# A change to a kernel

A Trainium2 kernel in Tile for eight cores. Each change is traced through the code before it is run; then its result is given, and at the end why.

## The inputs

From the reference program:

~~~python
kernel_name = 'mk_adaln_d1_jaxref_r2_8aa7f7'
_drawn_inputs = setup_float32
def setup_float32(seed: int=0):
    np.random.seed(seed)
    _w = jnp.asarray
    def _L0_attn_setup():
        import jax, jax.numpy as jnp
        import numpy as np
        B, S, E, H = (2, 1024, 1024, 16)
        D = E // H
        key = jax.random.key(0)
        ks = jax.random.split(key, 5)
        scale = 0.02
        return {'x': jax.random.normal(ks[0], (B, S, E), dtype=jnp.float32), 'Wq': jax.random.normal(ks[1], (E, E), dtype=jnp.float32) * scale, 'Wk': jax.random.normal(ks[2], (E, E), dtype=jnp.float32) * scale, 'Wv': jax.random.normal(ks[3], (E, E), dtype=jnp.float32) * scale, 'Wo': jax.random.normal(ks[4], (E, E), dtype=jnp.float32) * scale, 'bo': jnp.zeros((E,), dtype=jnp.float32)}
    _L0_attn_in = _L0_attn_setup()
    def _L0_ffn_setup():
        import jax, jax.numpy as jnp
        import numpy as np
        K = 2
        SCALING = 16.0 / 16.0
        key = jax.random.key(0)
        ks = jax.random.split(key, 7)
        B, T, D, O, E, R = (2, 2048, 1024, 1024, 8, 16)
        return {'x': jax.random.normal(ks[0], (B, T, D), dtype=jnp.float32), 'W': jax.random.normal(ks[1], (O, D), dtype=jnp.float32) * (1.0 / np.sqrt(D)), 'b': jax.random.normal(ks[2], (O,), dtype=jnp.float32) * 0.02, 'lora_A': jax.random.normal(ks[3], (E, R, D), dtype=jnp.float32) * (1.0 / np.sqrt(D)), 'lora_B': jax.random.normal(ks[4], (E, O, R), dtype=jnp.float32) * 0.02, 'gate_w': jax.random.normal(ks[5], (E, D), dtype=jnp.float32) * 0.02, 'gate_b': jax.random.normal(ks[6], (E,), dtype=jnp.float32) * 0.02}
    _L0_ffn_in = _L0_ffn_setup()
    _L0_c = _w((lambda *s: np.random.randn(*s).astype(np.float32) * 0.05)(4, 1024))
    _L0_wmod = _w((lambda *s: np.random.randn(*s).astype(np.float32) * 0.05)(1024, 6 * 1024) * 1024 ** (-0.5))
    _d = {'L0_attn_x': _L0_attn_in['x'], 'L0_attn_Wq': _L0_attn_in['Wq'], 'L0_attn_Wk': _L0_attn_in['Wk'], 'L0_attn_Wv': _L0_attn_in['Wv'], 'L0_attn_Wo': _L0_attn_in['Wo'], 'L0_attn_bo': _L0_attn_in['bo'], 'L0_ffn_W': _L0_ffn_in['W'], 'L0_ffn_b': _L0_ffn_in['b'], 'L0_ffn_lora_A': _L0_ffn_in['lora_A'], 'L0_ffn_lora_B': _L0_ffn_in['lora_B'], 'L0_ffn_gate_w': _L0_ffn_in['gate_w'], 'L0_ffn_gate_b': _L0_ffn_in['gate_b'], 'L0_c': _L0_c, 'L0_wmod': _L0_wmod}
    _x0 = _d['L0_attn_x']
    _d['L0_attn_x'] = jax.random.normal(jax.random.fold_in(jax.random.key(0), 1), (4, 1024, 1024), dtype=_x0.dtype)
    del _x0
    return _d
def setup_float32(seed=0):
    import zlib
    import numpy as np
    out = dict(_drawn_inputs(seed))
    spreads = {'L0_attn_bo': (0.0, 1.046)}
    factors = {'L0_attn_Wq': 8.0,
     'L0_attn_Wk': 8.0,
     'L0_attn_Wv': 5.798,
     'L0_attn_Wo': 5.807,
     'L0_ffn_b': 37.982,
     'L0_ffn_lora_A': 4.06,
     'L0_ffn_lora_B': 4.047,
     'L0_ffn_gate_w': 4.643,
     'L0_ffn_gate_b': 43.445}
    for name, (base, spread) in spreads.items():
        noise = np.random.default_rng([zlib.crc32(name.encode()), seed]).standard_normal(out[name].shape)
        drawn = base * np.exp(spread * noise) if base else spread * noise
        out[name] = jnp.asarray(drawn.astype(out[name].dtype))
    for name, factor in factors.items():
        out[name] = (out[name] * factor).astype(out[name].dtype)
    return out
def setup_inputs():
    return {k: jnp.asarray(v).astype(jnp.bfloat16) for k, v in setup_float32(0).items()}
~~~

## The kernel

This version passes the check below. Parts that the changes do not touch are left out, as marked.

~~~python
import concourse.bass as bass
import concourse.tile as tile
from concourse import mybir
from concourse.libnrt import (
    PhysicalAddress,
    TRN2_NUM_CORES_PER_NODE,
    get_dma_mask_from_physical,
    logical_to_physical_core_id,
)
from concourse.kernels.custom_comms.operand import DstId, remote_transfer
BF = mybir.dt.bfloat16
HF = mybir.dt.float16
F32 = mybir.dt.float32
ALU = mybir.AluOpType
ACTF = mybir.ActivationFunctionType
AX = mybir.AxisListType
ENG = mybir.EngineType
GROUPS = [list(range(8))]
BATCH = ("core_a", "core_b")
def input_shard_spec():
    return {
        "L0_attn_x": (BATCH, None, None),
        "L0_attn_Wq": ("hbm", None),
        "L0_attn_Wk": ("hbm", None),
        "L0_attn_Wv": ("hbm", None),
    }
def _arm_addr(arm, rank):
    lg = arm.logical % TRN2_NUM_CORES_PER_NODE
    return logical_to_physical_core_id(
        lg - lg % 8 + rank, arm.node_id_4 & 1, trn_type="TRN2"
    )
def p2p(tc, tcc, plan, idle=None):
    for arm in tc.SwitchCoreId([ENG.Pool], n=2 * TRN2_NUM_CORES_PER_NODE):
        lg = arm.logical % TRN2_NUM_CORES_PER_NODE
# ... lines 35 to 58 left out
def kernel(tc, ins, outs):
# ... lines 60 to 67 left out
    V, S, G, T = nc.vector, nc.scalar, nc.gpsimd, nc.tensor
# ... lines 69 to 71 left out
    def open_pool(p):
        o = p.__enter__()
        stack.append(p)
        managers[id(o)] = p
        return o
    def close_pool(n=1):
        for _ in range(n):
            stack.pop().__exit__(None, None, None)
    P = open_pool(tc.sbuf_pool(name="P", bufs=1))
    S.preload_act_table_set("natural_log_exp_and_others")
    eps_t = P.tile([128, 1], F32, name="eps_t")
    V.memset(eps_t[:], 1e-5)
    one_t = P.tile([128, 1], F32, name="one_t")
    V.memset(one_t[:], 1.0)
    Q = open_pool(tc.sbuf_pool(name="Q", bufs=1))
    H = open_pool(tc.sbuf_pool(name="H", bufs=1))
    A = open_pool(tc.sbuf_pool(name="A", bufs=1))
    psM = open_pool(tc.psum_pool(name="psM", bufs=4))
    psX = open_pool(tc.psum_pool(name="psX", bufs=4))
    def ps_m(shape, dt, name):
        return psM.tile(shape, dt, name=name, tag="mm")
    xall = Q.tile([128, 8, 1024], BF, name="xall", offset=0)
    xh = Q.tile([128, 8, 1024], HF, name="xh", offset=16384)
    c_sb = P.tile([32, 128], BF, name="c_sb")
# ... lines 96 to 98 left out
    for j in range(2):
        wm1.append(P.tile([128, 4, 256], BF, name="wm1", tag="nat", bufs=8))
# ... lines 101 to 104 left out
    def nat(src, name, shape=(128, 1024), pool=None):
        t = (pool or P).tile(list(shape), BF, name=name, tag="nat", bufs=8)
        dmas.append(nc.sync.dma_start(out=t[:], in_=src))
        return t
# ... lines 109 to 111 left out
    def load_weights():
        first = len(dmas)
# ... lines 114 to 120 left out
        for d in dmas[first:]:
            tc.add_manual_dep(
# ... lines 123 to 126 left out
    ident = P.tile([128, 128], BF, name="ident")
    identf = P.tile([128, 128], F32, name="identf")
# ... lines 129 to 134 left out
    identh = P.tile([128, 128], HF, name="identh")
    G.tensor_copy(out=identh[:], in_=identf[:])
    cmask = P.tile([128, 128], F32, name="cmask")
# ... lines 138 to 142 left out
    cmaskT = P.tile([128, 128], F32, name="cmaskT")
# ... lines 144 to 148 left out
    iota8 = P.tile([128, 8], F32, name="iota8")
    for i in range(8):
        G.memset(iota8[:, i : i + 1], float(i))
    sc_e = P.tile([128, 32], F32, name="sc_e")
    sc_c = P.tile([128, 32], F32, name="sc_c")
    scT = P.tile([128, 8, 3, 4], BF, name="scT")
# ... lines 155 to 158 left out
        S.copy(out=sc_c[:], in_=ct_ps[:])
        V.tensor_scalar_add(sc_e[:], sc_e[:], 1.0)
        V.reciprocal(sc_e[:], sc_e[:])
        V.tensor_tensor(out=sc_e[:], in0=sc_e[:], in1=sc_c[:], op=ALU.mult)
# ... lines 163 to 167 left out
    modR1 = P.tile([128, 8, 2], F32, name="modR1")
    modR2 = P.tile([128, 8, 4], F32, name="modR2")
    def modulation(wm, nt, modR, name, psum):
# ... lines 171 to 179 left out
        ms = P.tile([128, nt, 3, 4], F32, name=name + "_s")
        S.copy(out=ms[:], in_=pm[:])
        G.tensor_tensor(out=ms[:, :, 1, :], in0=ms[:, :, 1, :], in1=ms[:, :, 2, :], op=ALU.add)
        mo = P.tile([128, 8, nt], F32, name=name + "_o")
# ... lines 184 to 194 left out
    WqT = H.tile([128, 8, 512], BF, name="WqT")
    WkT = H.tile([128, 8, 512], BF, name="WkT")
    WvT = H.tile([128, 8, 512], BF, name="WvT")
    hT = H.tile([128, 8, 1024], HF, name="hT")
    def transpose_rows(src, dst, o, psum, eng):
        pt = psum([128, 8, 128], BF, "pt")
        for kt in range(8):
            T.transpose(pt[:, kt, :], src[:, kt * 128 : (kt + 1) * 128], ident[:])
        if eng is S:
            S.copy(out=dst[:, :, o * 128 : (o + 1) * 128], in_=pt[:])
        else:
            eng.tensor_copy(out=dst[:, :, o * 128 : (o + 1) * 128], in_=pt[:])
    def rsqrt(o, var):
        S.activation(o, var, ACTF.Ln, bias=eps_t[:, 0:1])
        S.activation(o, o, ACTF.Exp, scale=-0.5)
    def ln_stats(xt, pool):
        st = pool.tile([128, 2, 6], F32, name="st", tag="st", bufs=3)
        for u in range(2):
            V.bn_stats(out=st[:, u, :], in_=xt[:, u * 512 : (u + 1) * 512])
        mv = pool.tile([128, 2], F32, name="mv", tag="mv", bufs=3)
        V.bn_aggr(out=mv[:], in_=st[:])
        rs = pool.tile([128, 1], F32, name="rs", tag="rs", bufs=3)
        rsqrt(rs[:], mv[:, 1:2])
        return mv, rs
    def ln_apply(xt, xn, mv, rs, pool, eng):
        if eng is S:
            nb = pool.tile([128, 1], F32, name="nb", tag="nb", bufs=3)
            V.scalar_tensor_tensor(
                out=nb[:], in0=mv[:, 0:1], scalar=-1.0, in1=rs[:], op0=ALU.mult, op1=ALU.mult
            )
            S.activation(xn, xt, ACTF.Identity, bias=nb[:, 0:1], scale=rs[:, 0:1])
        else:
            eng.tensor_scalar(
                out=xn, in0=xt, scalar1=mv[:, 0:1], scalar2=rs[:, 0:1],
                op0=ALU.subtract, op1=ALU.mult,
            )
    mod1 = None
    sc_a = P.tile([128, 8], F32, name="sc_a")
    def transpose_x(hf, who):
        for e2 in range(4):
            pt = psX.tile([128, 2, 4, 128], HF, name="ptx", tag="x")
            for u in range(2):
                et = e2 * 2 + u
                for i in range(4):
                    T.transpose(
                        pt[:, u, i, :], xh[:, hf * 4 + i, et * 128 : (et + 1) * 128], identh[:]
                    )
            for u in range(2):
                et = e2 * 2 + u
                o_ap = hT[:, et, hf * 512 : (hf + 1) * 512]
                i_ap = pt[:, u, :, :].rearrange("p i t -> p (i t)")
                if who[e2] == "V":
                    V.tensor_scalar(
                        out=o_ap, in0=i_ap, scalar1=sc_a[:, et : et + 1],
                        scalar2=mod1[:, et : et + 1], op0=ALU.mult, op1=ALU.add,
                    )
                else:
                    S.activation(
                        o_ap, i_ap, ACTF.Identity, bias=mod1[:, et : et + 1],
                        scale=sc_a[:, et : et + 1],
                    )
    rs8 = P.tile([128, 8], F32, name="rs8")
    mv8 = P.tile([128, 8, 2], F32, name="mv8")
    def stats_v(i):
        st = P.tile([128, 2, 6], F32, name="st", tag="st", bufs=8)
        for u in range(2):
            V.bn_stats(out=st[:, u, :], in_=xall[:, i, u * 512 : (u + 1) * 512])
        V.bn_aggr(out=mv8[:, i, :], in_=st[:])
    def mean_s(i):
        S.activation(xh[:, i, :], xall[:, i, :], ACTF.Identity, scale=1.0 / 1024, accum_out=mv8[:, i, 0:1])
    def var_s(i):
        sm = P.tile([128, 2], F32, name="sm", tag="sm", bufs=4)
        S.mul(out=sm[:, 0:1], in_=mv8[:, i, 0:1], mul=-1.0)
        S.activation(xh[:, i, :], xall[:, i, :], ACTF.Square, bias=sm[:, 0:1], accum_out=sm[:, 1:2])
        S.mul(out=mv8[:, i, 1:2], in_=sm[:, 1:2], mul=1.0 / 1024)
    def rstd(lo, hi):
        rsqrt(rs8[:, lo:hi], mv8[:, lo:hi, 1])
    nb8 = P.tile([128, 8], F32, name="nb8")
    def apply_g(i):
        G.tensor_scalar(
            out=nb8[:, i : i + 1], in0=mv8[:, i, 0:1], scalar1=rs8[:, i : i + 1], scalar2=-1.0,
            op0=ALU.mult, op1=ALU.mult,
        )
        G.tensor_scalar(
            out=xh[:, i, :], in0=xall[:, i, :], scalar1=rs8[:, i : i + 1], scalar2=nb8[:, i : i + 1],
            op0=ALU.mult, op1=ALU.add,
        )
    def apply_v(i):
        V.tensor_scalar(
            out=xh[:, i, :], in0=xall[:, i, :], scalar1=mv8[:, i, 0:1], scalar2=rs8[:, i : i + 1],
            op0=ALU.subtract, op1=ALU.mult,
        )
    sc_f = P.tile([128, 8], F32, name="sc_f")
    gates = {}
    def mod_late():
        mod2 = modulation(lambda kt: wm2[kt // 2][:, kt % 2, :], 4, modR2, "mod2", ps_m)
        gates["m"] = mod2
    def mod_late_vecs():
        mod2 = gates["m"]
        G.tensor_scalar_add(sc_f[:], mod2[:, 16:24], 1.0)
        for c, name in ((0, "g_a"), (3, "g_f")):
            m = mod2[:, c * 8 : (c + 1) * 8]
            g = P.tile([128, 8], F32, name=name)
            s = P.tile([128, 8], F32, name=name + "s")
            G.tensor_scalar(out=s[:], in0=m, scalar1=0.0, scalar2=2.0, op0=ALU.is_ge, op1=ALU.mult)
            G.tensor_scalar_add(s[:], s[:], -1.0)
            G.tensor_tensor(out=g[:], in0=s[:], in1=m, op=ALU.mult)
            G.tensor_scalar_max(g[:], g[:], 0.25)
            G.tensor_tensor(out=g[:], in0=g[:], in1=s[:], op=ALU.mult)
            gates[name] = g
    Vt = A.tile([128, 8, 8, 65], HF, name="Vt")
    mx = A.tile([128, 4, 2, 8], F32, name="mx")
    ctxT = P.tile([128, 4, 1024], HF, name="ctxT")
    ctxall = P.tile([128, 8, 512], HF, name="ctxall")
    qk2 = {}
    ka_t = [A.tile([65, 2, 1024], HF, name=f"ka{i}") for i in range(3)]
    qa_t = [A.tile([65, 2, 1024], HF, name=f"qa{i}") for i in range(3)]
    clk = {"PE": 0.0, "V": 0.0, "S": 0.0, "G": 0.0}
    ready = {}
    ring, ring_n = [0.0] * 4, [0]
    p1_free = [0.0]
    class Unit:
        def __init__(self, f, pe, post=(), bank=None, need=(), give=None, lat=0.0):
            self.f, self.pe, self.post, self.bank = f, pe, post, bank
            self.need, self.give, self.lat = need, give, lat
        def start(self):
            t = clk["PE"]
            for n in self.need:
                t = max(t, ready.get(n, 1e9))
            if self.bank in ("g", "open"):
                t = max(t, ring[ring_n[0] % 4])
            if self.bank == "p1":
                t = max(t, p1_free[0])
            return t
        def issue(self):
            t = self.start()
            if self.pe:
                clk["PE"] = t + self.pe
            e = t + self.pe
            for eng, d in self.post:
                if eng == "*":
                    eng = pick()
                    d = d if eng == "V" else 1.5 * d
                    self.eng = {"V": V, "S": S}[eng]
                e = clk[eng] = max(clk[eng], e + 0.2) + d
            if self.bank in ("g", "open"):
                slot = ring_n[0] % 4
                ring_n[0] += 1
                ring[slot] = 1e9 if self.bank == "open" else e + 0.1
                if self.bank == "open":
                    open_slot.append(slot)
            elif self.bank == "close":
                ring[open_slot.pop(0)] = e + 0.1
            elif self.bank == "p1":
                p1_free[0] = e + 0.1
            if self.give:
                ready[self.give] = e + self.lat
            self.f(self) if self.post and self.post[0][0] == "*" else self.f()
    open_slot = []
    def pick():
        return "V" if max(clk["V"], clk["PE"]) <= max(clk["S"], clk["PE"]) + 1 else "S"
    def proj_qk(hp):
        res = []
        for n in range(2):
            for nm, WT_, aug in (("q", WqT, qa_t), ("k", WkT, ka_t)):
                st = {}
                def first(nm=nm, WT_=WT_, n=n, st=st):
                    if n == 0:
                        qk2[nm, hp] = A.tile([128, 1024], HF, name=nm + "p", tag=nm + "p", bufs=2)
                    st["ps"] = ps_m([128, 512], F32, "mm")
                    mms(nm, WT_, n, st, 0)
                def mms(nm, WT_, n, st, k0):
                    for kt in range(k0, k0 + 4):
                        T.matmul(
                            st["ps"][:], lhsT=WT_[:, kt, hp * 128 : (hp + 1) * 128],
                            rhs=hT[:, kt, n * 512 : (n + 1) * 512],
                            start=(kt == 0), stop=(kt == 7),
                        )
                def second(nm=nm, WT_=WT_, n=n, st=st, aug=aug):
                    mms(nm, WT_, n, st, 4)
                    t = qk2[nm, hp]
                    sl = t[:, n * 512 : (n + 1) * 512]
                    if nm == "q":
                        S.mul(out=sl, in_=st["ps"][:], mul=0.125)
                    else:
                        S.copy(out=sl, in_=st["ps"][:])
                    if n == 1:
                        for u in range(2):
                            nc.sync.dma_start(
                                out=aug[hp % 3][0:64, u, :], in_=t[u * 64 : (u + 1) * 64, :]
                            )
                g = f"qk{hp}" if n == 1 and nm == "k" else None
                res += [
                    Unit(first, 1.05, bank="open", need=[f"w{hp}"] if hp else []),
                    Unit(second, 1.05, [("S", 0.5)], bank="close", give=g, lat=0.2),
                ]
        return res
    def proj_v():
        res = []
        for i in range(8):
            st = {}
            def mms(k0, i, st):
                for kt in range(k0, k0 + 4):
                    T.matmul(
                        st["ps"][:], lhsT=hT[:, kt, i * 128 : (i + 1) * 128],
                        rhs=WvT[:, kt, :], start=(kt == 0), stop=(kt == 7),
                    )
            def first(i=i, st=st):
                st["ps"] = ps_m([128, 512], F32, "mm")
                mms(0, i, st)
            def second(i=i, st=st):
                mms(4, i, st)
                S.copy(out=Vt[:, i, :, 0:64], in_=st["ps"][:].rearrange("p (h d) -> p h d", h=8))
            res += [
                Unit(first, 1.05, bank="open", need=["wv"]),
                Unit(second, 1.05, [("S", 0.5)], bank="close", give=f"V{i}"),
            ]
        return res
    def pass1(hp):
        def unit(rows):
            q, k = qk2["q", hp], qk2["k", hp]
            ps = psA.tile([128, 2, 1024], F32, name="p1", tag="p1")
            c0, spans = 0, []
            for i in rows:
                n = 128 * (i + 1)
                d = 0
                while d < n:
                    w = min(n - d, 512 - (c0 + d) % 512)
                    for u in range(2):
                        T.matmul(
                            ps[:, u, c0 + d : c0 + d + w],
                            lhsT=q[u * 64 : (u + 1) * 64, i * 128 : (i + 1) * 128],
                            rhs=k[u * 64 : (u + 1) * 64, d : d + w], start=True, stop=True,
                        )
                    d += w
                spans.append((i, c0, c0 + n))
                c0 += n
            for i, a, b in spans:
                dg = ps[:, :, b - 128 : b]
                V.tensor_tensor(
                    out=dg, in0=dg, in1=cmask[:].unsqueeze(1).broadcast_to([128, 2, 128]), op=ALU.add
                )
            for i, a, b in spans:
                V.tensor_reduce(out=mx[:, hp, :, i], in_=ps[:, :, a:b], axis=AX.X, op=ALU.max)
            if rows == (3,):
                neg_max(hp)
        return [
            Unit(
                lambda rows=rows: unit(rows), pe, [("V", dve)], "p1", [f"qk{hp}"],
                f"nm{hp}" if rows == (3,) else None, 0.3,
            )
            for rows, pe, dve in (
                ((7,), 0.8, 2.7), ((6, 0), 0.75, 3.2), ((5, 1), 0.75, 3.2), ((4, 2), 0.75, 3.2), ((3,), 0.5, 1.9)
            )
        ]
    nmbs = {}
    def neg_max(hp):
        nmbs[hp] = A.tile([128, 16], HF, name="nmb", tag="nmb", bufs=2)
        V.tensor_scalar_mul(nmbs[hp][:], mx[:, hp].rearrange("p u i -> p (u i)"), -1.0 / 64)
    def max_rows(hp):
        nmb = nmbs[hp]
        pm = ps_m([16, 128], HF, "pm")
        T.transpose(pm[:], nmb[:], identh[:])
        mr = A.tile([16, 128], HF, name="mr", tag="mr", bufs=2)
        V.tensor_copy(out=mr[:], in_=pm[:])
        for u in range(2):
            nc.sync.dma_start(
                out=qa_t[hp % 3][64:65, u, :].rearrange("o (i t) -> o i t", i=8),
                in_=mr[u * 8 : (u + 1) * 8, :],
            )
    OFF = [1024]
    for j in range(8):
        OFF.append(OFF[-1] + 1024 - 128 * (j + 1))
    PTs, ctxs = {}, {}
    def scores(h):
        hp, u = h // 2, h % 2
        qa, ka = qa_t[hp % 3], ka_t[hp % 3]
        dms = {}
        def diag(j4):
            if j4 == 0:
                PTs[h] = A.tile([128, OFF[8]], BF, name="PT", tag="PT", bufs=2)
            ps = ps_m([128, 512], F32, "p2")
            for jj in range(4):
                sl = slice((j4 * 4 + jj) * 128, (j4 * 4 + jj + 1) * 128)
                T.matmul(
                    ps[:, jj * 128 : (jj + 1) * 128], lhsT=ka[:, u, sl], rhs=qa[:, u, sl],
                    start=True, stop=True,
                )
            dm = dms[j4] = A.tile([128, 4, 128], F32, name="dm", tag="dm", bufs=2)
            dv = dm[:].rearrange("p j t -> p (j t)")
            S.copy(out=dv, in_=ps[:])
            G.tensor_tensor(
                out=dm[:], in0=dm[:], in1=cmaskT[:].unsqueeze(1).broadcast_to([128, 4, 128]), op=ALU.add,
            )
        def diag_exp(j4):
            S.activation(
                PTs[h][:, j4 * 512 : (j4 + 1) * 512], dms[j4][:].rearrange("p j t -> p (j t)"), ACTF.Exp
            )
        def off(b):
            ps = ps_m([128, 512], F32, "p2")
            lo = 1024 + b * 512
            for j in range(8):
                s, e = max(lo, OFF[j]), min(lo + 512, OFF[j + 1])
                if s < e:
                    q0 = 128 * (j + 1) + s - OFF[j]
                    T.matmul(
                        ps[:, s - lo : e - lo], lhsT=ka[:, u, j * 128 : (j + 1) * 128],
                        rhs=qa[:, u, q0 : q0 + e - s], start=True, stop=True,
                    )
            S.activation(PTs[h][:, lo : lo + 512], ps[:], ACTF.Exp)
        need = [f"m{hp}"] + ([f"av{h - 2}"] if h > 1 else [])
        offs = [Unit(lambda b=b: off(b), 0.33, [("S", 0.48)], "g", need, f"pt{h}") for b in range(7)]
        dg = [
            Unit(lambda j=j: diag(j), 0.27, [("S", 0.48), ("G", 1.3)], "g", need, f"dm{h}{j}", 0.2)
            for j in range(2)
        ]
        ex = [
            Unit(lambda j=j: diag_exp(j), 0, [("S", 0.52)], None, [f"dm{h}{j}"], f"pt{h}") for j in range(2)
        ]
        return dg[:1] + offs[:2] + dg[1:] + offs[2:4] + ex[:1] + offs[4:] + ex[1:]
    def values(h):
        hp, u = h // 2, h % 2
        def half_(hf):
            if u == 0 and hf == 0:
                ctxs[hp] = A.tile([128, 8, 128], HF, name="ctx", tag="ctx", bufs=2)
            PT, ctx = PTs[h], ctxs[hp]
            av = ps_m([128, 4, 65], F32, "av")
            for ii in range(4):
                i = hf * 4 + ii
                for j in range(i + 1):
                    o0 = OFF[j] + (i - j - 1) * 128 if j < i else j * 128
                    T.matmul(
                        av[:, ii, :], lhsT=PT[:, o0 : o0 + 128], rhs=Vt[:, j, h, :],
                        start=(j == 0), stop=(j == i),
                    )
            rc = A.tile([128, 4], F32, name="rc", tag="rc", bufs=3)
            V.reciprocal(rc[:], av[:, :, 64])
            V.tensor_tensor(
                out=ctx[:, hf * 4 : hf * 4 + 4, u * 64 : (u + 1) * 64],
                in0=av[:, :, 0:64], in1=rc[:].unsqueeze(2).broadcast_to([128, 4, 64]),
                op=ALU.mult,
            )
        return [
            Unit(lambda: half_(0), 0.35, [("V", 0.6)], "g", [f"pt{h}", "V3"]),
            Unit(lambda: half_(1), 0.9, [("V", 0.6)], "g", [f"pt{h}", "V7"], f"av{h}"),
        ]
    cx = {}
    def open_ctx():
        cx["cm"] = tc.collective(replica_groups=GROUPS, shared_outs=[ctxall[:]], sems=4, stream="ctx")
        cx["cc"] = cx["cm"].__enter__()
    def send_ctx(hp):
        pt = ps_m([128, 8, 128], HF, "ptc")
        for i in range(8):
            T.transpose(pt[:, i, :], ctxs[hp][:, i, :], identh[:])
        V.tensor_copy(out=ctxT[:, hp, :], in_=pt[:].rearrange("p i t -> p (i t)"))
        def plan(rank):
            g = rank % 2
            return [
                (rank - g + d, ctxT[:, hp, d * 512 : (d + 1) * 512], ctxall[:, 4 * g + hp, :], cx["cc"].sems[hp], 8)
                for d in range(2)
            ]
        p2p(tc, cx["cc"], plan)
    def wait_ctx(hp):
        cx["cc"].wait_inc(cx["cc"].sems[hp], 16, acquire=[ctxall[:, hp, :], ctxall[:, 4 + hp, :]])
    def ctx_first():
        for hp in range(3):
            wait_ctx(hp)
        close_pool()
        small["pool"] = open_pool(tc.psum_pool(name="psB", bufs=4, reuse_waits="tile"))
    small, po = {}, {}
    def ps_b(shape, dt, name):
        return small["pool"].tile(shape, dt, name=name, tag="z")
    def out_a(t, hf, kts):
        if kts[0] == 0:
            po[t, hf] = (ps_b if t < 2 else ps_m)([128, 512], F32, "po")
        ps = po[t, hf]
        ks = [g * 4 + hp for hp in kts for g in range(2)]
        for n, kt in enumerate(ks):
            T.matmul(
                ps[:], lhsT=ctxall[:, kt, t * 128 : (t + 1) * 128],
                rhs=late["WoT"][:, kt, hf * 512 : (hf + 1) * 512],
                start=(kts[0] == 0 and n == 0), stop=(kts[-1] == 3 and n == len(ks) - 1),
            )
    lns = {}
    def add_a(t):
        sm = F.tile([128, 4], F32, name="sms", tag="sms", bufs=4)
        for hf in range(2):
            sl = x1[:, t, hf * 512 : (hf + 1) * 512]
            V.scalar_tensor_tensor(
                out=sl, in0=po[t, hf][:], scalar=1.0, in1=sl, op0=ALU.mult, op1=ALU.add,
                accum_out=sm[:, hf : hf + 1],
            )
        V.tensor_scalar(
            out=sm[:, 2:3], in0=sm[:, 0:1], scalar1=sm[:, 1:2], scalar2=-1.0 / 1024, op0=ALU.add, op1=ALU.mult
        )
        lns[t] = sm
    def rstd_a(t):
        sm = lns[t]
        sq = F.tile([128, 1024], HF, name="sq", tag="sq", bufs=2)
        S.activation(sq[:], x1[:, t, :], ACTF.Square, bias=sm[:, 2:3], accum_out=sm[:, 3:4])
        S.activation(sm[:, 3:4], sm[:, 3:4], ACTF.Ln, scale=1.0 / 1024, bias=eps_t[:, 0:1])
        S.activation(sm[:, 3:4], sm[:, 3:4], ACTF.Exp, scale=-0.5)
    late = {}
    def ones():
        G.memset(Vt[:, :, :, 64:65], 1.0)
        for t in ka_t:
            G.memset(t[64:65, :, :], 64.0)
    def open_late():
        late["WoT"] = Q.tile([128, 8, 1024], BF, name="WoT", offset=0)
        late["WT"] = Q.tile([128, 8, 1024], BF, name="WT", offset=16384)
    AT = P.tile([128, 8, 136], BF, name="AT")
    lBT = P.tile([128, 1024], BF, name="lBT")
    gbb = P.tile([128, 2, 1024], F32, name="gbb")
    bcf = P.tile([128, 2, 8], F32, name="bcf")
    bch = P.tile([128, 2, 2, 8], BF, name="bch")
    gbc = P.tile([128, 8], F32, name="gbc")
    x1 = P.tile([128, 4, 1024], F32, name="x1")
    def bias_a(u):
        brow = P.tile([8, 128], BF, name="brow", tag="brow", bufs=2)
        nc.sync.dma_start(out=brow[:], in_=(bo, bf)[u][:].rearrange("(k p) -> k p", p=128))
        pb = ps_m([128, 8], BF, "pb")
        T.transpose(pb[:], brow[:], ident[0:8, 0:8])
        V.tensor_tensor(out=bcf[:, u, :], in0=pb[:], in1=(gates["g_a"], gates["g_f"])[u][:], op=ALU.mult)
        G.tensor_copy(out=bch[:, u, 0, :], in_=bcf[:, u, :])
        G.tensor_tensor(out=bch[:, u, 1, :], in0=bcf[:, u, :], in1=bch[:, u, 0, :], op=ALU.subtract)
    def bias_b(u, hf):
        pr = ps_m([128, 512], F32, "pr")
        for k4 in range(4):
            kt = hf * 4 + k4
            for w in range(2):
                T.matmul(
                    pr[:, k4 * 128 : (k4 + 1) * 128],
                    lhsT=bch[:, u, w, kt : kt + 1].broadcast_to([128, 128]),
                    rhs=ident[:], start=(w == 0), stop=(w == 1),
                )
        S.copy(out=gbb[:, u, hf * 512 : (hf + 1) * 512], in_=pr[:])
    def x1_prep(t):
        G.tensor_tensor(out=x1[:, t, :], in0=rows["x", t][:], in1=gbb[:, 0, :], op=ALU.add)
        used(("x", t))
    def gate_w():
        pg = ps_m([128, 8, 8], BF, "pg")
        for kt in range(8):
            T.transpose(pg[:, kt, :], rows["gw"][:, kt * 128 : (kt + 1) * 128], ident[0:8, 0:8])
        V.tensor_copy(out=AT[:, :, 128:136], in_=pg[:])
        gbr = P.tile([128, 8], BF, name="gbr")
        nc.sync.dma_start(out=gbr[:], in_=gb_[:].unsqueeze(0).broadcast_to([128, 8]))
        G.tensor_copy(out=gbc[:], in_=gbr[:])
        used("gw")
    def lora_scale():
        lbn = rows["lb"]
        for ot in range(8):
            G.tensor_scalar(
                out=lbn[:, ot, :, :], in0=lbn[:, ot, :, :], scalar1=gates["g_f"][:, ot : ot + 1], scalar2=1.0,
                op0=ALU.mult, op1=ALU.mult,
            )
    def lora_b(u):
        pl = ps_m([128, 8, 128], BF, "pl")
        for ot in range(8):
            T.transpose(pl[:, ot, :], rows["lb"][:, ot, :, :].rearrange("p e r -> p (e r)"), ident[:])
        o_ap = pl[:].rearrange("p o t -> p (o t)")
        if u.eng is S:
            S.copy(out=lBT[:], in_=o_ap)
        else:
            V.tensor_copy(out=lBT[:], in_=o_ap)
        used("lb")
    rows, queue, taken, done = {}, [], [0], set()
    def stage(key, src, parts=128):
        queue.append((key, src, parts))
    def prefetch(upto):
        while taken[0] < min(upto, len(queue)):
            key, src, parts = queue[taken[0]]
            if key == "lb":
                rows[key] = P.tile([128, 8, 8, 16], BF, name="lbn", tag="nat", bufs=8)
# ... lines 668 to 674 left out
            taken[0] += 1
    def used(key):
        done.add(key)
        low = 0
        while low < len(queue) and queue[low][0] in done:
            low += 1
        prefetch(low + 8)
    def rowT(key, dst, o):
        def f(u):
            transpose_rows(rows[key], late[dst] if isinstance(dst, str) else dst, o, ps_m, u.eng)
            used(key)
        return f
    def scale(key, g, o):
        def f():
            t = rows[key]
            G.tensor_scalar(
                out=t[:], in0=t[:], scalar1=gates[g][:, o : o + 1], scalar2=1.0, op0=ALU.mult, op1=ALU.mult
            )
        return f
    def after(f, n):
        def g(u):
            f(u)
            prefetch(n)
        return g
    fill, pool_q = [], []
    def simple_w(kind, o, give, n=None):
        dst = {"q": WqT, "k": WkT, "v": WvT}[kind]
        if kind != "v" and o == 1:
            f = after(lambda u: transpose_rows(wqk[kind, o], dst, o, ps_m, u.eng), n)
        else:
            src = {"q": Wq, "k": Wk, "v": Wv}[kind]
            stage((kind, o), src[o * 128 : (o + 1) * 128, :])
            f = rowT((kind, o), dst, o)
        fill.append(Unit(f, 0.53, [("*", 0.6)], "g", give=give, lat=0.2))
    def gated_w(src, name, g, o):
        key = (name, o)
        stage(key, src[o * 128 : (o + 1) * 128, :])
        pool_q.append(Unit(scale(key, g, o), 0, [("G", 1.1)], None, ["gates"], key, 0.2))
        pool_q[-1].key = key
        fill.append(Unit(rowT(key, name, o), 0.53, [("*", 0.6)], "g", [key]))
    vs = {}
    def token(tok):
        kind, n = tok[:-1], tok[-1]
        if kind == "w":
            simple_w("q", int(n), None, 3)
            simple_w("k", int(n), tok, 4)
        elif kind == "wv":
            simple_w("v", int(n), "wv" if n == "3" else None)
        elif kind == "qk":
            fill.extend(proj_qk(int(n)))
        elif kind == "V":
            vs["all"] = vs.get("all") or proj_v()
            fill.extend(vs["all"][2 * int(n) : 2 * int(n) + 2])
        elif kind == "Wo":
            gated_w(Wo, "WoT", "g_a", int(n))
        elif kind == "Wf":
            gated_w(W, "WT", "g_f", int(n))
        elif kind == "bA":
            fill.append(Unit(lambda: bias_a(int(n)), 0.1, [("V", 0.3)], "g", ["gates"], tok, 0.2))
        elif kind == "bB":
            for hf in range(2):
                fill.append(
                    Unit(
                        lambda hf=hf: bias_b(int(n), hf), 0.53, [("S", 0.5)], "g", ["bA" + n],
                        "bias" if hf and n == "1" else None,
                    )
                )
        elif tok == "mod2":
            fill.append(Unit(lambda: (mod_late(), prefetch(8)), 0.9, [("V", 0.5)], "g", give="mod2", lat=5.0))
        elif tok == "vecs":
            fill.append(
                Unit(lambda: (mod_late_vecs(), open_ctx(), open_late()), 0, [("G", 3.0)], None, ["mod2"], "gates")
            )
        elif tok == "lora":
            stage("la", lA[:, :, :].rearrange("e r d -> (e r) d"))
            fill.append(Unit(rowT("la", AT, 0), 0.53, [("*", 0.6)], "g"))
            stage("gw", gw[:, :], 8)
            fill.append(Unit(gate_w, 0.1, [("V", 0.15)], "g"))
        elif tok == "lorab":
            stage("lb", None)
            pool_q.append(Unit(lora_scale, 0, [("G", 2.0)], None, ["gates"], "lb", 0.2))
            pool_q[-1].key = "lb"
            fill.append(Unit(lora_b, 0.53, [("*", 0.6)], "g", ["lb"]))
        elif kind == "x":
            t = int(n)
            stage(("x", t), x[0, bass.ds(half * 512 + t * 128, 128), :])
            pool_q.append(Unit(lambda: x1_prep(t), 0, [("G", 2.4)], None, ["bias"]))
            pool_q[-1].key = ("x", t)
        elif tok == "oaw":
            fill.append(Unit(ctx_first, 0, [("G", 0.3)], None, ["cx2", "nm3"], "oaw"))
        elif kind == "oa":
            for hf in range(2):
                fill.append(Unit(lambda hf=hf: out_a(int(n), hf, (0, 1, 2)), 1.58, (), None, ["oaw"]))
        else:
            raise ValueError(tok)
    ORDER = """w1 mod2 wv1 wv2 qk1 wv0 lora vecs wv3 w2 V0 V1 V2 Wo0 Wo1 bA0 V3 V4 Wo2 V5 Wo3 bA1 V6 Wo4 bB0 qk2
        w3 Wo5 bB1 lorab V7 Wo6 Wo7 x0 Wf0 qk3 x1 Wf1 Wf2 Wf3 x2 Wf4 x3 Wf5 Wf6 Wf7 oaw oa0 oa1"""
    for tok in ORDER.split():
        token(tok)
    p1s = [u for hp in range(4) for u in pass1(hp)]
    pms = [
        Unit(lambda hp=hp: max_rows(hp), 0.1, [("V", 0.2)], "g", [f"nm{hp}"], f"m{hp}", 2.6) for hp in range(4)
    ]
    heads = []
    for h in range(8):
        sc, vl = scores(h), (values(h - 1) if h else [])
        heads += sc[:6] + vl + sc[6:]
        if h % 2 == 0 and h:
            heads.append(
                Unit(
                    lambda hp=h // 2 - 1: send_ctx(hp), 0.6, [("V", 0.7), ("G", 0.8)], "g", [f"av{h - 1}"],
                    f"cx{h // 2 - 1}", 3.0,
                )
            )
    heads += values(7) + [Unit(lambda: send_ctx(3), 0.6, [("V", 0.7), ("G", 0.8)], "g", ["av7"], "cx3", 3.0)]
    def merge():
        streams = [pms, p1s, heads, fill]
        while any(streams):
            best = None
            for pr, st in enumerate(streams):
                if not st:
                    continue
                wait = max(0.0, st[0].start() - clk["PE"] - 0.05)
                if pr == 2 and wait == 0 and clk["S"] > clk["PE"] + 0.78 and fill:
                    wait = clk["S"] - clk["PE"] - 0.78
                if best is None or wait < best[0]:
                    best = (wait, st)
            assert best[0] < 1e8
            best[1].pop(0).issue()
            if clk["G"] <= clk["PE"] and pool_q and pool_q[0].start() <= clk["PE"] and pool_q[0].key in rows:
                pool_q.pop(0).issue()
        while pool_q:
            pool_q.pop(0).issue()
    head = proj_qk(0)
    with tc.manual_schedule(engines={ENG.PE, ENG.DVE, ENG.Activation, ENG.Pool}):
        silu()
        mod1 = modulation(lambda kt: wm1[kt // 4][:, kt % 4, :], 2, modR1, "mod1", ps_m)
        load_weights()
        warm = ps_m([128, 512], F32, "warm")
# ... lines 814 to 844 left out
        for u in head[:4]:
            u.issue()
        transpose_x(1, "SVSV")
    close_pool()
    psA = open_pool(tc.psum_pool(name="psA", bufs=1, reuse_waits="tile"))
    with tc.manual_schedule(engines={ENG.PE, ENG.DVE, ENG.Activation, ENG.Pool}):
        prefetch(2)
        for u in fill[:2] + head[4:]:
            u.issue()
        del fill[:2]
        clk.update(PE=4.2, V=1.2, S=5.0, G=0.0)
        ready.update(qk0=5.0, w1=1.2)
        merge()
        out_a(2, 0, (0, 1, 2))
        out_a(2, 1, (0, 1, 2))
        wait_ctx(3)
    cx["cm"].__exit__(None, None, None)
    for p in (A, H):
        m = managers[id(p)]
        stack.remove(m)
        m.__exit__(None, None, None)
    F = open_pool(tc.sbuf_pool(name="F", bufs=1, reuse_waits="tile"))
    recvb = F.tile([128, 4, 8, 1024], BF, name="recvb")
    PIECES = [(0, 0, 1024), (1, 0, 1024), (2, 0, 1024), (3, 0, 512), (3, 512, 768), (3, 768, 1024)]
    ccx = tc.collective(replica_groups=GROUPS, shared_outs=[recvb[:]], sems=len(PIECES), stream="out")
    cc = ccx.__enter__()
    NINC = 3 * 16 + 4 * 8
    ybs = {}
    def send_y(p, yb):
        t, lo, hi = PIECES[p]
        def plan(rank):
            if rank == 0:
                return []
            return [(0, yb[:, lo:hi], recvb[:, t, rank, lo:hi], cc.sems[p], 16 if rank < 4 else 8)]
        p2p(tc, cc, plan, recvb[:, t, 0, lo:hi])
    def arrivals(p):
        t, lo, hi = PIECES[p]
        for arm in tc.SwitchCoreId([ENG.Pool, ENG.SP], n=2 * TRN2_NUM_CORES_PER_NODE):
            if arm.logical % 8 == 0:
                o = out[:, :, lo:hi].rearrange("b (g t p) e -> t p (b g) e", g=2, t=4)[t]
                nc.sync.dma_start(out=o[:, 0, :], in_=ybs[t][:, lo:hi])
                cc.wait_inc(cc.sems[p], NINC, acquire=[recvb[:, t, 1:8, lo:hi]])
                nc.sync.dma_start(out=o[:, 1:8, :], in_=recvb[:, t, 1:8, lo:hi])
    def ffn_apply(t):
        xn = F.tile([128, 1024], HF, name="xn", tag="xn", bufs=4)
        V.tensor_scalar(
            out=xn[:], in0=x1[:, t, :], scalar1=lns[t][:, 2:3], scalar2=lns[t][:, 3:4],
            op0=ALU.add, op1=ALU.mult,
        )
        G.tensor_tensor(out=x1[:, t, :], in0=x1[:, t, :], in1=gbb[:, 1, :], op=ALU.add)
        return xn
    def ffn_t(xn):
        h2 = F.tile([128, 8, 128], HF, name="h2", tag="h2", bufs=3)
        pts = []
        for u in range(2):
            pt = ps_b([128, 4, 128], HF, "pth")
            for k4 in range(4):
                kt = u * 4 + k4
                T.transpose(pt[:, k4, :], xn[:, kt * 128 : (kt + 1) * 128], identh[:])
            pts.append(pt)
        return h2, pts
    def ffn_h(hp_, u, eng):
        h2, pts = hp_
        for k4 in range(4):
            kt = u * 4 + k4
            if eng is V:
                V.tensor_scalar(
                    out=h2[:, kt, :], in0=pts[u][:, k4, :], scalar1=sc_f[:, kt : kt + 1],
                    scalar2=gates["m"][:, 8 + kt : 9 + kt], op0=ALU.mult, op1=ALU.add,
                )
            else:
                S.activation(
                    h2[:, kt, :], pts[u][:, k4, :], ACTF.Identity, bias=gates["m"][:, 8 + kt : 9 + kt],
                    scale=sc_f[:, kt : kt + 1],
                )
    def ffn_pa(t, h2):
        pa = ps_b([128, 136], F32, "pa")
        for kt in range(8):
            T.matmul(pa[:], lhsT=h2[:, kt, :], rhs=AT[:, kt, :], start=(kt == 0), stop=(kt == 7))
        return pa
    def ffn_g(pa):
        lg = F.tile([128, 8], F32, name="lg", tag="lg", bufs=2)
        V.tensor_tensor(out=lg[:], in0=pa[:, 128:136], in1=gbc[:], op=ALU.add)
        m8 = F.tile([128, 8], F32, name="m8", tag="m8", bufs=2)
        V.max(out=m8[:], in_=lg[:])
        ix = F.tile([128, 8], mybir.dt.uint32, name="ix", tag="ix", bufs=2)
        V.max_index(out=ix[:], in_max=m8[:], in_values=lg[:])
        ixf = F.tile([128, 2], F32, name="ixf", tag="ixf", bufs=2)
        V.tensor_copy(out=ixf[:], in_=ix[:, 0:2])
        ge = F.tile([128, 4], F32, name="ge", tag="ge", bufs=2)
        S.activation(ge[:, 2:3], m8[:, 0:1], ACTF.Exp, scale=-1.0, bias=m8[:, 1:2])
        S.activation(ge[:, 3:4], ge[:, 2:3], ACTF.Ln, bias=one_t[:, 0:1])
        S.activation(ge[:, 0:1], ge[:, 3:4], ACTF.Exp, scale=-1.0)
        S.activation(ge[:, 1:2], ge[:, 0:1], ACTF.Identity, scale=-1.0, bias=one_t[:, 0:1])
        return pa, ixf, ge
    def ffn_xa(pa, ixf, ge):
        gt = F.tile([128, 2, 8], F32, name="gt", tag="gt", bufs=2)
        for u in range(2):
            V.tensor_scalar(
                out=gt[:, u, :], in0=iota8[:], scalar1=ixf[:, u : u + 1], scalar2=ge[:, u : u + 1],
                op0=ALU.is_equal, op1=ALU.mult,
            )
        V.tensor_tensor(out=gt[:, 0, :], in0=gt[:, 0, :], in1=gt[:, 1, :], op=ALU.add)
        xa = F.tile([128, 8, 16], HF, name="xa", tag="xa", bufs=2)
        V.tensor_tensor(
            out=xa[:], in0=pa[:, 0:128].rearrange("p (e r) -> p e r", e=8),
            in1=gt[:, 0, :].unsqueeze(2).broadcast_to([128, 8, 16]), op=ALU.mult,
        )
        return xa
    def ffn_x(xa):
        pxa = ps_b([128, 128], HF, "pxa")
        T.transpose(pxa[:], xa[:].rearrange("p e r -> p (e r)"), identh[:])
        xaT = F.tile([128, 128], HF, name="xaT", tag="xaT", bufs=2)
        V.tensor_copy(out=xaT[:], in_=pxa[:])
        return xaT
    def ffn_b(t, h2, hf):
        ps = ps_m([128, 512], F32, "py")
        for kt in range(8):
            T.matmul(
                ps[:], lhsT=h2[:, kt, :], rhs=late["WT"][:, kt, hf * 512 : (hf + 1) * 512],
                start=(kt == 0), stop=False,
            )
        return ps
    def ffn_c(t, pss, xaT, hfs):
        if hfs[0] == 0:
            ybs[t] = F.tile([128, 1024], BF, name="yb", tag="yb", bufs=4)
        yb = ybs[t]
        for hf in hfs:
            T.matmul(
                pss[hf][:], lhsT=xaT[:], rhs=lBT[:, hf * 512 : (hf + 1) * 512], start=False, stop=True
            )
        for p, (tt, lo, hi) in enumerate(PIECES):
            if tt != t or not hfs[0] * 512 <= lo < hfs[-1] * 512 + 512:
                continue
            c = lo
            while c < hi:
                e = min(hi, (c // 512 + 1) * 512)
                V.tensor_tensor(
                    out=yb[:, c:e], in0=pss[c // 512][:, c % 512 : (e - 1) % 512 + 1],
                    in1=x1[:, t, c:e], op=ALU.add,
                )
                c = e
            send_y(p, yb)
    with tc.manual_schedule(engines={ENG.PE, ENG.DVE, ENG.Activation, ENG.Pool}):
        xn, hb, xa, pa, gg = {}, {}, {}, {}, {}
        for t in range(3):
            out_a(t, 0, (3,))
            out_a(t, 1, (3,))
        add_a(0)
        rstd_a(0)
        add_a(1)
        out_a(3, 0, (0, 1, 2, 3))
        add_a(2)
        xn[0] = ffn_apply(0)
        hb[0] = ffn_t(xn[0])
        rstd_a(1)
        out_a(3, 1, (0, 1, 2, 3))
        ffn_h(hb[0], 0, V)
        ffn_h(hb[0], 1, S)
        xn[1] = ffn_apply(1)
        rstd_a(2)
        pa[0] = ffn_pa(0, hb[0][0])
        hb[1] = ffn_t(xn[1])
        add_a(3)
        for t in range(4):
            h2 = hb[t][0]
            pss = {0: ffn_b(t, h2, 0)}
            if t == 0:
                gg[0] = ffn_g(pa[0])
            if t < 3:
                ffn_h(hb[t + 1], 0, V)
                ffn_h(hb[t + 1], 1, S)
                pa[t + 1] = ffn_pa(t + 1, hb[t + 1][0])
            if t == 0:
                xa[0] = ffn_xa(*gg[0])
            if t < 2:
                xn[t + 2] = ffn_apply(t + 2)
            if t == 3:
                xaT = ffn_x(xa[t])
                ffn_c(t, pss, xaT, (0,))
            pss[1] = ffn_b(t, h2, 1)
            if t < 3:
                gg[t + 1] = ffn_g(pa[t + 1])
                xa[t + 1] = ffn_xa(*gg[t + 1])
                xaT = ffn_x(xa[t])
                if t == 0:
                    rstd_a(3)
                ffn_c(t, pss, xaT, (0, 1))
            else:
                ffn_c(t, pss, xaT, (1,))
            if t < 2:
                hb[t + 2] = ffn_t(xn[t + 2])
    for p in range(len(PIECES)):
        arrivals(p)
    ccx.__exit__(None, None, None)
    while stack:
        close_pool()
~~~

## The check

Each version is built for the chip and then run in the instruction-level simulator with its race detector on. The run must end, and the outputs must be finite and agree with the reference within bounds. A version can fail by a data race, a semaphore race, a deadlock, NaN or inf, wrong values, a read of memory that it has not written, or a refusal by the build. The simulator fills memory that was never written with NaN and refuses most reads of bytes that still belong to an earlier tile. Tile gives a tile its slot at its first write; tiles of one tag take their slots in the order in which the code first writes them, while other ready work may be reordered; a deadlock over slots is found when the kernel is built.

## Change 1, to the kernel above

~~~diff
--- before.py
+++ after.py
@@ -307,8 +307,8 @@
     ctxT = P.tile([128, 4, 1024], HF, name="ctxT")
     ctxall = P.tile([128, 8, 512], HF, name="ctxall")
     qk2 = {}
-    ka_t = [A.tile([65, 2, 1024], HF, name=f"ka{i}") for i in range(3)]
-    qa_t = [A.tile([65, 2, 1024], HF, name=f"qa{i}") for i in range(3)]
+    ka_t = [A.tile([65, 2, 1024], HF, name=f"ka{i}") for i in range(4)]
+    qa_t = [A.tile([65, 2, 1024], HF, name=f"qa{i}") for i in range(4)]
     clk = {"PE": 0.0, "V": 0.0, "S": 0.0, "G": 0.0}
     ready = {}
     ring, ring_n = [0.0] * 4, [0]
@@ -330,21 +330,23 @@
             t = self.start()
             if self.pe:
                 clk["PE"] = t + self.pe
-            e = t + self.pe
+            e, freed = t + self.pe, None
             for eng, d in self.post:
                 if eng == "*":
                     eng = pick()
                     d = d if eng == "V" else 1.5 * d
                     self.eng = {"V": V, "S": S}[eng]
                 e = clk[eng] = max(clk[eng], e + 0.2) + d
+                freed = freed or e
+            freed = freed or e
             if self.bank in ("g", "open"):
                 slot = ring_n[0] % 4
                 ring_n[0] += 1
-                ring[slot] = 1e9 if self.bank == "open" else e + 0.1
+                ring[slot] = 1e9 if self.bank == "open" else freed + 0.1
                 if self.bank == "open":
                     open_slot.append(slot)
             elif self.bank == "close":
-                ring[open_slot.pop(0)] = e + 0.1
+                ring[open_slot.pop(0)] = freed + 0.1
             elif self.bank == "p1":
                 p1_free[0] = e + 0.1
             if self.give:
@@ -352,7 +354,7 @@
             self.f(self) if self.post and self.post[0][0] == "*" else self.f()
     open_slot = []
     def pick():
-        return "V" if max(clk["V"], clk["PE"]) <= max(clk["S"], clk["PE"]) + 1 else "S"
+        return "V" if max(clk["V"], clk["PE"]) <= max(clk["S"], clk["PE"]) + 0.3 else "S"
     def proj_qk(hp):
         res = []
         for n in range(2):
@@ -360,7 +362,7 @@
                 st = {}
                 def first(nm=nm, WT_=WT_, n=n, st=st):
                     if n == 0:
-                        qk2[nm, hp] = A.tile([128, 1024], HF, name=nm + "p", tag=nm + "p", bufs=2)
+                        qk2[nm, hp] = A.tile([128, 1024], HF, name=nm + "p", tag=nm + "p", bufs=4)
                     st["ps"] = ps_m([128, 512], F32, "mm")
                     mms(nm, WT_, n, st, 0)
                 def mms(nm, WT_, n, st, k0):
@@ -381,7 +383,7 @@
                     if n == 1:
                         for u in range(2):
                             nc.sync.dma_start(
-                                out=aug[hp % 3][0:64, u, :], in_=t[u * 64 : (u + 1) * 64, :]
+                                out=aug[hp % 4][0:64, u, :], in_=t[u * 64 : (u + 1) * 64, :]
                             )
                 g = f"qk{hp}" if n == 1 and nm == "k" else None
                 res += [
@@ -459,7 +461,7 @@
         V.tensor_copy(out=mr[:], in_=pm[:])
         for u in range(2):
             nc.sync.dma_start(
-                out=qa_t[hp % 3][64:65, u, :].rearrange("o (i t) -> o i t", i=8),
+                out=qa_t[hp % 4][64:65, u, :].rearrange("o (i t) -> o i t", i=8),
                 in_=mr[u * 8 : (u + 1) * 8, :],
             )
     OFF = [1024]
@@ -468,7 +470,7 @@
     PTs, ctxs = {}, {}
     def scores(h):
         hp, u = h // 2, h % 2
-        qa, ka = qa_t[hp % 3], ka_t[hp % 3]
+        qa, ka = qa_t[hp % 4], ka_t[hp % 4]
         dms = {}
         def diag(j4):
             if j4 == 0:
@@ -767,8 +769,9 @@
                 fill.append(Unit(lambda hf=hf: out_a(int(n), hf, (0, 1, 2)), 1.58, (), None, ["oaw"]))
         else:
             raise ValueError(tok)
-    ORDER = """w1 mod2 wv1 wv2 qk1 wv0 lora vecs wv3 w2 V0 V1 V2 Wo0 Wo1 bA0 V3 V4 Wo2 V5 Wo3 bA1 V6 Wo4 bB0 qk2
-        w3 Wo5 bB1 lorab V7 Wo6 Wo7 x0 Wf0 qk3 x1 Wf1 Wf2 Wf3 x2 Wf4 x3 Wf5 Wf6 Wf7 oaw oa0 oa1"""
+    ORDER = """w1 mod2 qk1 wv2 w2 wv1 wv0 vecs wv3 qk2 w3 V0 bA1 qk3 Wo0 Wo1 Wo2 V1 Wo3 bA0 V2 bB0 V3 Wo4
+        lorab V4 bB1 V5 V6 V7 lora Wo5 Wo6 Wo7 Wf0 x0 x1 Wf1 Wf2 Wf3 Wf4 Wf5 Wf6 x2 Wf7 x3 oaw oa0 oa1"""
+    BACKLOG = (0.91, 0.6, 1.37, 1.22)
     for tok in ORDER.split():
         token(tok)
     p1s = [u for hp in range(4) for u in pass1(hp)]
@@ -783,10 +786,10 @@
             heads.append(
                 Unit(
                     lambda hp=h // 2 - 1: send_ctx(hp), 0.6, [("V", 0.7), ("G", 0.8)], "g", [f"av{h - 1}"],
-                    f"cx{h // 2 - 1}", 3.0,
+                    f"cx{h // 2 - 1}", 4.6,
                 )
             )
-    heads += values(7) + [Unit(lambda: send_ctx(3), 0.6, [("V", 0.7), ("G", 0.8)], "g", ["av7"], "cx3", 3.0)]
+    heads += values(7) + [Unit(lambda: send_ctx(3), 0.6, [("V", 0.7), ("G", 0.8)], "g", ["av7"], "cx3", 4.6)]
     def merge():
         streams = [pms, p1s, heads, fill]
         while any(streams):
@@ -795,8 +798,8 @@
                 if not st:
                     continue
                 wait = max(0.0, st[0].start() - clk["PE"] - 0.05)
-                if pr == 2 and wait == 0 and clk["S"] > clk["PE"] + 0.78 and fill:
-                    wait = clk["S"] - clk["PE"] - 0.78
+                if pr == 2 and wait == 0 and fill:
+                    wait = max(0.0, clk["S"] - clk["PE"] - BACKLOG[min(3, int(clk["PE"] / 33))])
                 if best is None or wait < best[0]:
                     best = (wait, st)
             assert best[0] < 1e8
@@ -1004,36 +1007,41 @@
         xn[1] = ffn_apply(1)
         rstd_a(2)
         pa[0] = ffn_pa(0, hb[0][0])
-        hb[1] = ffn_t(xn[1])
         add_a(3)
         for t in range(4):
             h2 = hb[t][0]
             pss = {0: ffn_b(t, h2, 0)}
             if t == 0:
                 gg[0] = ffn_g(pa[0])
-            if t < 3:
+                hb[1] = ffn_t(xn[1])
+                ffn_h(hb[1], 0, V)
+                xa[0] = ffn_xa(*gg[0])
+                ffn_h(hb[1], 1, S)
+                xn[2] = ffn_apply(2)
+                pss[1] = ffn_b(t, h2, 1)
+                rstd_a(3)
+                ffn_c(t, pss, ffn_x(xa[t]), (0, 1))
+                pa[1] = ffn_pa(1, hb[1][0])
+                hb[2] = ffn_t(xn[2])
+                gg[1] = ffn_g(pa[1])
+                xa[1] = ffn_xa(*gg[1])
+            elif t < 3:
                 ffn_h(hb[t + 1], 0, V)
                 ffn_h(hb[t + 1], 1, S)
                 pa[t + 1] = ffn_pa(t + 1, hb[t + 1][0])
-            if t == 0:
-                xa[0] = ffn_xa(*gg[0])
-            if t < 2:
-                xn[t + 2] = ffn_apply(t + 2)
-            if t == 3:
+                if t == 1:
+                    xn[3] = ffn_apply(3)
+                pss[1] = ffn_b(t, h2, 1)
+                gg[t + 1] = ffn_g(pa[t + 1])
+                xa[t + 1] = ffn_xa(*gg[t + 1])
+                ffn_c(t, pss, ffn_x(xa[t]), (0, 1))
+                if t == 1:
+                    hb[3] = ffn_t(xn[3])
+            else:
                 xaT = ffn_x(xa[t])
                 ffn_c(t, pss, xaT, (0,))
-            pss[1] = ffn_b(t, h2, 1)
-            if t < 3:
-                gg[t + 1] = ffn_g(pa[t + 1])
-                xa[t + 1] = ffn_xa(*gg[t + 1])
-                xaT = ffn_x(xa[t])
-                if t == 0:
-                    rstd_a(3)
-                ffn_c(t, pss, xaT, (0, 1))
-            else:
+                pss[1] = ffn_b(t, h2, 1)
                 ffn_c(t, pss, xaT, (1,))
-            if t < 2:
-                hb[t + 2] = ffn_t(xn[t + 2])
     for p in range(len(PIECES)):
         arrivals(p)
     ccx.__exit__(None, None, None)
~~~

### Trace

1. Hunks in order.
   - `ka_t`, `qa_t` go from 3 to 4 tiles of `[65, 2, 1024]` HF.
   - `issue` books the ring slot free at the first post engine's end (`freed`), a build-time clock only.
   - `pick` threshold 1 becomes 0.3.
   - `qp`/`kp` bufs go from 2 to 4.
   - `hp % 3` becomes `hp % 4` in `proj_qk`, `max_rows` and `scores`.
   - `ORDER` is permuted, and `BACKLOG` is added.
   - `cx` latency 3.0 becomes 4.6, and the `merge` heads penalty is changed.
   - The FFN loop is reordered: `hb`, `xn`, `pa`, `rstd_a(3)`, tags `z`, `mm`, `h2`, `xa`.

2. Augmented tiles. Which sites index them? The `proj_qk` DMA to `aug[hp % 4][0:64...]`, the `max_rows` DMA to `qa_t[hp % 4][64:65...]`, and the reads in `scores`. All three changed together. For hp = 0..3 the indices are 0, 1, 2, 3, so no tile is reused. Row 64 of the new `ka3` is written by `for t in ka_t: G.memset(t[64:65, :, :], 64.0)`, which iterates over the list and so includes it. The call of `ones` is in a left-out part. Row 64 of `qa3` comes from `max_rows(3)`, ahead of `scores(6)` through need `m3`.

3. Space grows. `ka`/`qa` add 2 × 4096 B and `qp`/`kp` add 2 × 2 × 2048 B, 16384 B in all. Adding up the printed tiles:
   - P: nat 16384, ctxT 8192, ctxall 8192, gbb 8192, x1 16384, AT 2176, lBT 2048, and about 5000 of small tiles: about 66500.
   - Q: 32768.
   - H: 3 × 8192 + 16384 = 40960.
   - A: Vt 8320, mx 256, ka and qa 32768, qp and kp 16384, PT 2 × 9216, dm 4096, ctx 4096, small tiles about 670: about 85020.
   - Total: about 225250 B, about 220 KiB; before the change it was about 204 KiB.

   The Trainium skill gives 224 KiB (229376 B) active per partition, and about 208 KiB once a 16 KiB descriptor scratch is set aside. The sum is about 4100 B inside the first figure and about 12 KiB past the second. Whether this build keeps the full scratch is not shown: the setup lines 60 to 71 are left out. This stays open as the main risk; it is not a shown refusal.

4. `ORDER`: does any row tile get used before it is staged? The queue is now wv2, q2, k2, wv1, wv0, wv3, q3, k3, Wo0..Wo4, lb, la, gw, Wo5..Wo7, Wf0, x0, x1, Wf1..Wf6, x2, Wf7, x3. `w1` and `mod2` remain the first three units, so `fill[:2]` and `prefetch(8)` are as before. First use: wv2, index 0, is loaded. Middle: after k3, `low` is 8 and `prefetch(16)` reaches gw. Then `low` holds at 14 until la is used, so 22 entries are loaded, x1 included. While x0 (index 20) is pending, `low + 8` is 28, which covers Wf1..Wf6. Once x0 and x1 are consumed the window grows. The window is never over 8 entries against `bufs=8`, and each prefetch past the first 8 entries follows a `used` call in code. Part of `prefetch` is left out.

5. Are values produced before their readers after the permutation? `vecs` precedes `bA1`, `bA0` and all scale units through need `gates`. `bias` is given by the second `bB1` half, yet `x1_prep` reads `gbb[:, 0, :]`, written by `bB0`. `bB0` still stands before `bB1`, so both halves are written. The `V` units need `wv`, given by `wv3`; 2, 1, 0, 3 fills all four `WvT` blocks first. `qk2` follows `w2` and `qk3` follows `w3`. `lora` now runs late but fills `AT` before `ffn_pa`.

6. Can `merge` reach `assert best[0] < 1e8`? The fill head Wo0 needs its pool scale, which needs `gates` and G not ahead of PE. `bA1` and `qk3` stand before Wo0, and `qk3` alone adds 8.4 of PE. `qk2`, `w3` and `V0` also follow `vecs`, so pool units can go earlier. While `p1s` remain, each has a finite wait on V and pushes PE forward. Total G work is near 55: 16 scales at 1.1, `lb` 2.0, four x at 2.4, 16 diagonals at 1.3, and sends. The heads run far longer. No stuck state shows.

7. PSUM `mm` slots with the `freed` rule: an open tile still books `1e9`, and `second` needs no new slot, so it can always issue. For diag the first post is `S.copy(out=dv, in_=ps[:])`, the only bank reader; G touches `dm` alone. For `send_ctx` it is the V copy. The real waits come from Tile's tracking, so an early booking costs time only. `nmb` with 2 bufs: `neg_max(2)` must follow `max_rows(0)` in code. `pms` has first priority, and ten slow `p1` units separate nm0 from nm2.

8. `oaw` closes psA with `close_pool()`. Needs `nm3` and `cx2` put all `p1` units and `send_ctx(2)` before it. The kernel then waits for sems 0..2, which the peer raises by sends that precede its own wait; `send_ctx(3)` follows on both. No cross-core cycle arises.

9. FFN tag `z`, 4 slots. Order: four po, pth0 ×2, pa0, pth1 ×2, pxa0, pa1, pth2 ×2, pa2, pxa1, pth3 ×2, pa3, pxa2, pxa3. pth1b needs a slot of po or pth0, whose readers `add_a` and `ffn_h(hb[0], ...)` stand earlier. At pa1 the holders are pa0, pth1 ×2 and pxa0. `xa[0] = ffn_xa(*gg[0])` and both `ffn_h(hb[1], ...)` stand before it, and so does the copy in `ffn_x`. pth2 finds only pa1 live. Trips t = 1 and 2 repeat with pa2 and pa3; t = 3 has pxa3 alone. Every release precedes its demand.

10. FFN tag `mm`: po of t = 2, 3 is read by `add_a(2)` and `add_a(3)`, ahead of the loop. py00 and py01 take two slots and free in `ffn_c(0)`. `h2` bufs 3: the fourth is first written at t = 2, after `ffn_b(0, h2, 1)` and `pa[0]`. `xa` bufs 2: xa2 is written at t = 1 after `ffn_x(xa[0])`, and xa3 at t = 2 after `ffn_x(xa[1])`.

11. `rstd_a(3)` reads `lns[3]`, set by `add_a(3)` before the loop, and stands at t = 0, before `ffn_apply(3)` at t = 1. So `lns[3][:, 3:4]` is written, and `Square` reads `x1` before G adds `gbb`. `xn[2]` follows `rstd_a(2)`. The names `hb[1]`, `hb[2]`, `hb[3]`, `pa[1..3]` are all set before use. For t = 3, `pss[1]` is set before `ffn_c(t, pss, xaT, (1,))`. Each `send_y` runs once per piece.

12. Weighing. Order, slots and semaphores close. The riskiest new access is the K=65 matmul on `ka3`, closed by the loop in `ones`. The one open matter is the 220 KiB total, which fits the active bytes but not a full scratch reserve; that reserve is not in the printed lines. Expected: the change passes, with a build refusal for space as the main alternative.

Verdict before the run: it passes the check (chance of passing: 64 in 100).

### Result

The version was refused by the build.

~~~text
ValueError: Not enough space for pool "A" with 83.03125 kb per partition, max_allocated=0 in MemoryType.SB. There was 70.65625 kb per partition left
Pool allocated at kernel.py:89
~~~

## Trying a fix

Step 3 found it: its 85020 B for `A` is the message's 83.03125 kb, against 70.65625 kb left, 12672 B too much. The early `qk2` and `qk3` want the 16384 B added, so `x1` instead shares the bytes of `hT`, whose last readers are the `V7` matmuls.

~~~diff
--- before.py
+++ after.py
@@ -196,5 +196,5 @@
     WkT = H.tile([128, 8, 512], BF, name="WkT")
     WvT = H.tile([128, 8, 512], BF, name="WvT")
-    hT = H.tile([128, 8, 1024], HF, name="hT")
+    hT = Q.tile([128, 8, 1024], HF, name="hT", offset=32768)
     def transpose_rows(src, dst, o, psum, eng):
         pt = psum([128, 8, 128], BF, "pt")
@@ -611,5 +611,5 @@
     bch = P.tile([128, 2, 2, 8], BF, name="bch")
     gbc = P.tile([128, 8], F32, name="gbc")
-    x1 = P.tile([128, 4, 1024], F32, name="x1")
+    x1 = None
     def bias_a(u):
         brow = P.tile([8, 128], BF, name="brow", tag="brow", bufs=2)
@@ -632,4 +632,7 @@
         S.copy(out=gbb[:, u, hf * 512 : (hf + 1) * 512], in_=pr[:])
     def x1_prep(t):
+        nonlocal x1
+        if t == 0:
+            x1 = Q.tile([128, 4, 1024], F32, name="x1", offset=32768)
         G.tensor_tensor(out=x1[:, t, :], in0=rows["x", t][:], in1=gbb[:, 0, :], op=ALU.add)
         used(("x", t))
@@ -761,5 +764,5 @@
             t = int(n)
             stage(("x", t), x[0, bass.ds(half * 512 + t * 128, 128), :])
-            pool_q.append(Unit(lambda: x1_prep(t), 0, [("G", 2.4)], None, ["bias"]))
+            pool_q.append(Unit(lambda: x1_prep(t), 0, [("G", 2.4)], None, ["bias", "V7"]))
             pool_q[-1].key = ("x", t)
         elif tok == "oaw":
~~~

`P` and `H` each lose 16384 B and `Q` gains 16384 B, so `A` should find 86.65625 kb for 83.03125 kb; `F` keeps its room, as `P` plus `Q` is unchanged. The need `V7` puts the first write of `x1` after every read of `hT` in code, and no fill unit up to `V7` waits for `x0`. The new risk is a later Pool queue in `merge`; a slot deadlock hidden by the refusal is the other. A pass is likelier. Chance of passing: 73 in 100.

The patched version was refused by the build.

~~~text
AssertionError
~~~

### A second try, on top of the first

By its byte counts the first try cured the space fault, but its patch likely broke the trace order. The bare `AssertionError` names no line; of the printed lines, `assert best[0] < 1e8` in `merge` fits. A fill unit such as Wf1 waits for a key that only a popped Pool unit gives. `pool_q` pops in order, and only with G not ahead of PE. The added need `V7` held x0, and all behind it, through V5, V6 and V7, while heads stand at `values(0)` and leave G nearly idle. After V7, about 17 of scales and x units meet about 20 of diagonals and sends, so heads can run out first. A repair needs bytes dead before `bias`: `WqT` and `WkT`, 16384 B together, die at `qk3`, ahead of `bB1`.

~~~diff
--- before.py
+++ after.py
@@ -193,8 +193,8 @@
             cc.wait_inc(cc.sems[0], inc, acquire=[modR[:]])
         return modR[:].rearrange("p r c -> p (r c)")
-    WqT = H.tile([128, 8, 512], BF, name="WqT")
-    WkT = H.tile([128, 8, 512], BF, name="WkT")
+    WqT = Q.tile([128, 8, 512], BF, name="WqT", offset=32768)
+    WkT = Q.tile([128, 8, 512], BF, name="WkT", offset=40960)
     WvT = H.tile([128, 8, 512], BF, name="WvT")
-    hT = Q.tile([128, 8, 1024], HF, name="hT", offset=32768)
+    hT = H.tile([128, 8, 1024], HF, name="hT")
     def transpose_rows(src, dst, o, psum, eng):
         pt = psum([128, 8, 128], BF, "pt")
@@ -764,5 +764,5 @@
             t = int(n)
             stage(("x", t), x[0, bass.ds(half * 512 + t * 128, 128), :])
-            pool_q.append(Unit(lambda: x1_prep(t), 0, [("G", 2.4)], None, ["bias", "V7"]))
+            pool_q.append(Unit(lambda: x1_prep(t), 0, [("G", 2.4)], None, ["bias"]))
             pool_q[-1].key = ("x", t)
         elif tok == "oaw":
~~~

`WqT` and `WkT` fill 32768 to 49152 of `Q`, just the bytes of `x1`, so the totals stay as in the first try and `A` fits. The need is `bias` alone again, so `merge` issues the units in the order of change 1, whose `A` total already counted tiles of the heads. `qk3` precedes `bB1`, so `x1` is first written after the last weight read in code. A fault hidden later, or another assertion, is the remaining risk. Chance of passing: 77 in 100.

The patched version passed the check.

The run confirms that `A` now fits and that the build and simulator accept the result; the patched version was not run on a chip. The patch cures the fault and keeps every line of change 1. It gives up separate bytes for `x1`, whose first write must follow the `WqT` and `WkT` reads, which `qk3` before `bB1` already gives in code; Tile makes that write wait for the last of those reads. The blame on need `V7` stays unproven: the last patch also moved the shared bytes.

## Why change 1 failed

The rule: all SBUF pools open at once must together fit the usable bytes per partition, so `A` must fit in what `P`, `Q` and `H` leave. The limit comes from the build, and the Trainium skill's figure of about 208 KiB usable agrees with it. Before the change `A` was 67.03125 KiB and fitted with 3.625 KiB to spare; either 8 KiB addition alone would exceed that (not run).

On a chip. The build refuses this version, so no program exists and nothing reaches a chip.

The trace in hindsight. Step 3 found the fault and did not conclude. It said "Whether this build keeps the full scratch is not shown" and called the matter open. That took for granted that the 16 KiB reserve might be available to tiles, although no printed line gives it back.

With the usable figure taken as the limit, the step's own numbers settled it: about 204 KiB fits under about 208 KiB, and 16 KiB of growth cannot fit in the roughly 4 KiB remaining. That the earlier version passed at about 204 KiB does not by itself tell the two limits apart. Uncertainty of a few hundred bytes in `P` could not cover 12 KiB.

Step 12 repeated the error: it saw that the total does not fit a full reserve, but set that aside because "that reserve is not in the printed lines" and expected a pass. Its conclusion on order and slots was not tested by the refused build; the patched version, which keeps the new `ORDER` and the slot counts, passed.

To carry over. When a change adds tiles or raises `bufs` in an SBUF pool, add the growth to the sum of all pools open at once and compare it with the roughly 208 KiB usable per partition on trn2, not the 224 KiB active. An excess well beyond the error of the sum is a refusal.
